# Placement of the early key-maximum, far-count and shift results in PSUM banks 0 and 7, their waits around tile K2, and the height of the projection-bias operand

A Trainium2 kernel in raw Bass, reviewed for correctness before it was run.

## The reference

~~~python
import numpy as np
import jax
import jax.numpy as jnp
def _softmax(x, axis=-1):
    return jax.nn.softmax(x, axis=axis)
def _gelu(x):
    return jax.nn.gelu(x, approximate=True)
def _silu(x):
    return jax.nn.silu(x)
def _sigmoid(x):
    return jax.nn.sigmoid(x)
def _layernorm(x, axis=-1, eps=1e-05):
    m = jnp.mean(x, axis=axis, keepdims=True)
    v = jnp.var(x, axis=axis, keepdims=True)
    return (x - m) / jnp.sqrt(v + eps)
def _scatter_add(tgt, idx, src, axis=0):
    return tgt.at[idx].add(src)
def _segment_sum(src, seg, n):
    return jax.ops.segment_sum(src, seg, n)
kernel_name = 'mk_gps_d1_gnn_r8_4f7cbd'
def setup_inputs(seed: int=0):
    np.random.seed(seed)
    _w = jnp.asarray
    def _rec_inputs():
        import jax
        import jax.numpy as jnp
        _gk = jax.random.key(seed)
        x = -8.776e-05 + 1 * jax.random.normal(jax.random.fold_in(_gk, 1), (6250, 256), jnp.float32)
        src = jax.random.randint(jax.random.fold_in(_gk, 2), (100000,), 0, 6250, jnp.int32)
        dst = jax.random.randint(jax.random.fold_in(_gk, 3), (100000,), 0, 6250, jnp.int32)
        _o = jnp.argsort(dst, stable=True)
        src = src[_o]
        dst = dst[_o]
        edge_type_16 = jax.random.randint(jax.random.fold_in(_gk, 12), (100000,), 0, 16, jnp.int32)
        edge_weight1 = jax.random.uniform(jax.random.fold_in(_gk, 13), (100000, 1), jnp.float32, 0.0, 0.999998)
        return (x, src, dst, edge_type_16, edge_weight1)
    x, src, dst, edge_type_16, edge_weight1 = _rec_inputs()
    def _L0_gnn_setup():
        import jax, jax.numpy as jnp
        import numpy as np
        N_NODES = 2500
        N_EDGES = 40000
        NUM_RELS = 16
        IN_FEAT = 256
        OUT_FEAT = 256
        key = jax.random.key(seed)
        k_h, k_w, k_n, k_s, k_d, k_r = jax.random.split(key, 6)
        h = jax.random.normal(k_h, (N_NODES, IN_FEAT), dtype=jnp.float32)
        weight = jax.random.normal(k_w, (NUM_RELS, IN_FEAT, OUT_FEAT), dtype=jnp.float32)
        norm = jax.random.uniform(k_n, (N_EDGES, 1), dtype=jnp.float32)
        src = jax.random.randint(k_s, (N_EDGES,), 0, N_NODES, dtype=jnp.int32)
        dst = jax.random.randint(k_d, (N_EDGES,), 0, N_NODES, dtype=jnp.int32)
        rel_type = jax.random.randint(k_r, (N_EDGES,), 0, NUM_RELS, dtype=jnp.int32)
        return {'h': h, 'weight': weight, 'norm': norm, 'src': src, 'dst': dst, 'rel_type': rel_type}
    _L0_gnn_all = _L0_gnn_setup()
    _L0_gnn_in = {k: v for k, v in _L0_gnn_all.items() if k in ('weight',)}
    del _L0_gnn_all
    def _L0_mix_setup():
        import jax, jax.numpy as jnp
        import numpy as np
        B, N, C, H = (8, 2048, 256, 8)
        D = C // H
        GH = C // 4
        key = jax.random.key(seed)
        ks = jax.random.split(key, 6)
        s = 0.02
        return {'x': jax.random.normal(ks[0], (B, N, C), dtype=jnp.float32), 'Wqkv': jax.random.normal(ks[1], (C, 3 * C), dtype=jnp.float32) * s, 'Wproj': jax.random.normal(ks[2], (C, C), dtype=jnp.float32) * s, 'bproj': jnp.zeros((C,), dtype=jnp.float32), 'ln_g': jnp.ones((C,), dtype=jnp.float32), 'ln_b': jnp.zeros((C,), dtype=jnp.float32), 'Wg1': jax.random.normal(ks[3], (C, GH), dtype=jnp.float32) * s, 'bg1': jnp.zeros((GH,), dtype=jnp.float32), 'Wg2': jax.random.normal(ks[4], (GH, C), dtype=jnp.float32) * s, 'bg2': jnp.zeros((C,), dtype=jnp.float32)}
    _L0_mix_all = _L0_mix_setup()
    _L0_mix_in = {k: v for k, v in _L0_mix_all.items() if k in ('Wqkv', 'Wproj', 'bproj', 'ln_g', 'ln_b', 'Wg1', 'bg1', 'Wg2', 'bg2')}
    del _L0_mix_all
    def _L0_ffn_setup():
        import jax, jax.numpy as jnp
        import numpy as np
        NUM_EXPERTS = 8
        TOP_K = 2
        B, S, D = (8, 1024, 256)
        def _moe(tokens, router_w, w1, b1, w2, b2):
            N = tokens.shape[0]
            E = router_w.shape[0]
            logits = tokens.astype(jnp.float32) @ router_w.astype(jnp.float32).T
            probs = jax.nn.softmax(logits, axis=-1)
            rw, re = jax.lax.top_k(probs, TOP_K)
            if TOP_K > 1:
                rw = rw / jnp.maximum(rw.sum(-1, keepdims=True), 1e-12)
            rw = rw.astype(tokens.dtype)
            combine = jnp.zeros((N, E), tokens.dtype).at[jnp.arange(N)[:, None], re].set(rw)
            out = tokens
            for e in range(E):
                h = jax.nn.gelu(tokens @ w1[e] + b1[e], approximate=False)
                y = h @ w2[e] + b2[e]
                out = out + combine[:, e:e + 1] * y
            return out
        key = jax.random.key(seed)
        ks = jax.random.split(key, 4)
        scale = 1.0 / np.sqrt(D).astype(np.float32)
        return {'input_embeddings': jax.random.normal(ks[0], (B, S, D), jnp.float32), 'router_w': jax.random.normal(ks[1], (NUM_EXPERTS, D), jnp.float32) * scale, 'w1': jax.random.normal(ks[2], (NUM_EXPERTS, D, D), jnp.float32) * scale, 'b1': jnp.zeros((NUM_EXPERTS, D), jnp.float32), 'w2': jax.random.normal(ks[3], (NUM_EXPERTS, D, D), jnp.float32) * scale, 'b2': jnp.zeros((NUM_EXPERTS, D), jnp.float32)}
    _L0_ffn_all = _L0_ffn_setup()
    _L0_ffn_in = {k: v for k, v in _L0_ffn_all.items() if k in ('router_w', 'w1', 'b1', 'w2', 'b2')}
    del _L0_ffn_all
    return {'x': x, 'src': src, 'dst': dst, 'edge_type_16': edge_type_16, 'edge_weight1': edge_weight1, 'L0_gnn_weight': _L0_gnn_in['weight'], 'L0_mix_Wqkv': _L0_mix_in['Wqkv'], 'L0_mix_Wproj': _L0_mix_in['Wproj'], 'L0_mix_bproj': _L0_mix_in['bproj'], 'L0_mix_ln_g': _L0_mix_in['ln_g'], 'L0_mix_ln_b': _L0_mix_in['ln_b'], 'L0_mix_Wg1': _L0_mix_in['Wg1'], 'L0_mix_bg1': _L0_mix_in['bg1'], 'L0_mix_Wg2': _L0_mix_in['Wg2'], 'L0_mix_bg2': _L0_mix_in['bg2'], 'L0_ffn_router_w': _L0_ffn_in['router_w'], 'L0_ffn_w1': _L0_ffn_in['w1'], 'L0_ffn_b1': _L0_ffn_in['b1'], 'L0_ffn_w2': _L0_ffn_in['w2'], 'L0_ffn_b2': _L0_ffn_in['b2']}
def reference(x, src, dst, edge_type_16, edge_weight1, L0_gnn_weight, L0_mix_Wqkv, L0_mix_Wproj, L0_mix_bproj, L0_mix_ln_g, L0_mix_ln_b, L0_mix_Wg1, L0_mix_bg1, L0_mix_Wg2, L0_mix_bg2, L0_ffn_router_w, L0_ffn_w1, L0_ffn_b1, L0_ffn_w2, L0_ffn_b2):
    import jax
    import jax.numpy as jnp
    def _L0_gnn_ref(h, weight, norm, src, dst, rel_type):
        import jax, jax.numpy as jnp
        import numpy as np
        N_NODES = 2500
        N_EDGES = 40000
        NUM_RELS = 16
        IN_FEAT = 256
        OUT_FEAT = 256
        transformed = jnp.einsum('ni,rio->rno', h, weight)
        msg = transformed[rel_type, src] * norm
        out = jax.ops.segment_sum(msg, dst, num_segments=h.shape[0])
        return out
    def _L0_mix_ref(x, Wqkv, Wproj, bproj, ln_g, ln_b, Wg1, bg1, Wg2, bg2):
        import jax, jax.numpy as jnp
        import numpy as np
        B, N, C, H = (8, 2048, 256, 8)
        D = C // H
        GH = C // 4
        b, n, c = x.shape
        h, d = (H, D)
        qkv = (x @ Wqkv).reshape(b, n, 3, h, d)
        q, k, v = (qkv[:, :, 0], qkv[:, :, 1], qkv[:, :, 2])
        k = jax.nn.softmax(k, axis=1)
        context = jnp.einsum('bnhd,bnhv->bhdv', k, v)
        out = jnp.einsum('bnhd,bhdv->bnhv', q, context).reshape(b, n, c)
        mu = jnp.mean(x, axis=-1, keepdims=True)
        var = jnp.var(x, axis=-1, keepdims=True)
        xn = (x - mu) * jax.lax.rsqrt(var + 1e-05) * ln_g + ln_b
        hgate = jax.nn.gelu(xn @ Wg1 + bg1, approximate=False)
        gate = jax.nn.sigmoid(hgate @ Wg2 + bg2)
        return out * gate @ Wproj + bproj
    def _L0_ffn_ref(input_embeddings, router_w, w1, b1, w2, b2):
        import jax, jax.numpy as jnp
        import numpy as np
        NUM_EXPERTS = 8
        TOP_K = 2
        B, S, D = (8, 1024, 256)
        def _moe(tokens, router_w, w1, b1, w2, b2):
            N = tokens.shape[0]
            E = router_w.shape[0]
            logits = tokens.astype(jnp.float32) @ router_w.astype(jnp.float32).T
            probs = jax.nn.softmax(logits, axis=-1)
            rw, re = jax.lax.top_k(probs, TOP_K)
            if TOP_K > 1:
                rw = rw / jnp.maximum(rw.sum(-1, keepdims=True), 1e-12)
            rw = rw.astype(tokens.dtype)
            combine = jnp.zeros((N, E), tokens.dtype).at[jnp.arange(N)[:, None], re].set(rw)
            out = tokens
            for e in range(E):
                h = jax.nn.gelu(tokens @ w1[e] + b1[e], approximate=False)
                y = h @ w2[e] + b2[e]
                out = out + combine[:, e:e + 1] * y
            return out
        b, s, d = input_embeddings.shape
        tokens = input_embeddings.reshape(b * s, d)
        return _moe(tokens, router_w, w1, b1, w2, b2).reshape(b, s, d)
    xn = _layernorm(x, axis=-1)
    x = x + _L0_gnn_ref(xn, L0_gnn_weight, edge_weight1, src, dst, edge_type_16) + _L0_mix_ref(xn[None], L0_mix_Wqkv, L0_mix_Wproj, L0_mix_bproj, L0_mix_ln_g, L0_mix_ln_b, L0_mix_Wg1, L0_mix_bg1, L0_mix_Wg2, L0_mix_bg2)[0]
    x = x + _L0_ffn_ref(_layernorm(x, axis=-1)[None], L0_ffn_router_w, L0_ffn_w1, L0_ffn_b1, L0_ffn_w2, L0_ffn_b2)[0]
    return x
_drawn_inputs = setup_inputs
def setup_inputs(seed=0):
    import zlib
    import numpy as np
    out = dict(_drawn_inputs(seed))
    spreads = {'L0_mix_bproj': (0.0, 0.8),
     'L0_mix_ln_g': (1.0, 0.6),
     'L0_mix_ln_b': (0.0, 0.8),
     'L0_mix_bg1': (0.0, 0.8),
     'L0_mix_bg2': (0.0, 0.8),
     'L0_ffn_b1': (0.0, 0.8),
     'L0_ffn_b2': (0.0, 2.0)}
    factors = {'L0_mix_Wqkv': 8.0,
     'L0_mix_Wproj': 8.0,
     'L0_mix_Wg1': 8.0,
     'L0_mix_Wg2': 8.0,
     'L0_ffn_router_w': 4.879,
     'L0_ffn_w1': 4.852,
     'L0_ffn_w2': 4.367}
    for name, (base, spread) in spreads.items():
        noise = np.random.default_rng([zlib.crc32(name.encode()), seed]).standard_normal(out[name].shape)
        drawn = base * np.exp(spread * noise) if base else spread * noise
        out[name] = jnp.asarray(drawn.astype(out[name].dtype))
    for name, factor in factors.items():
        out[name] = (out[name] * factor).astype(out[name].dtype)
    return out
~~~

## The kernel before

This version passed the check below.

Parts that the change does not touch are left out, as marked.

~~~python
import itertools
import math
from contextlib import ExitStack
import concourse.bass as bass
from concourse import mybir
ALU = mybir.AluOpType
ACT = mybir.ActivationFunctionType
AX = mybir.AxisListType
F32 = mybir.dt.float32
F32R = mybir.dt.float32r
I32 = mybir.dt.int32
U32 = mybir.dt.uint32
P = 128
EPS = 1e-5
HI, LO = 0, 1
PASSES = ((HI, HI), (LO, HI), (HI, LO))
class Tally:
    def __init__(self, sem):
        self.sem, self.n = sem, 0
    def inc(self, instruction):
        instruction.then_inc(self.sem, 1)
        self.n = self.n + 1
# ... lines 23 to 25 left out
def gps_layer(nc, x, src, dst, rel, norm, Wr, Wqkv, Wproj, bproj, ln_g, ln_b, Wg1, bg1, Wg2, bg2,
              router_w, w1, b1, w2, b2, out):
    N, C = x.shape
    E = src.shape[0]
    R = Wr.shape[0]
    X = router_w.shape[0]
    G = Wg1.shape[1]
    NT = -(-N // P)
    TAIL = N - (NT - 1) * P
    NP = NT // 2
    CC = C // P
    HEAD = C // 8
    NB = P // HEAD
    EPT = 16
    SUP = 4
    ROOTS, FIRST_ROOTS = (7, 1), (6, 0)
    EARLY = 3
    CUT = 3
    PART = (CUT, 2)
    WIN = P
    STEP = 64
    PIECES = 4
    SHIFT = 4
    TAIL_GROUPS = 6
    ER = 99
    EB = 8
    ET = ER * EB
    EROW = EB * P
    K2 = 24
    KNOWN = 22
    LIMIT = KNOWN * P * R
    BIAS_FROM = K2 + K2 // 2
    ROWS = 4
    STAGES = 10
    EDGE_AT = 5
    PAD_DST = -100000
    XW = C + 1
    KVW = C + XW
    KEPT = K2
    HELD = 4
    REST = NT - KEPT - HELD
    GROUPS = -(-REST // 7)
    WC = 4
    AHEAD = 2 * X
    BEGUN = 1
    FAR = 1 << 19
    SLOTS = 7
    RING = 16
    GAP = 1264
    CW = 32
    BP_LO = 32
# ... lines 77 to 79 left out
    table = nc.dram_tensor("table", [NT * P * R, C], F32).ap()
    kv_d = nc.dram_tensor("kv_d", [NT, P, KVW], F32).ap()
    xt_d = nc.dram_tensor("xt_d", [NT, P, 2 * C], F32).ap()
    hg_d = nc.dram_tensor("hg_d", [NT, 2 * G, P], F32).ap()
    dsl_d = nc.dram_tensor("dsl_d", [P, ET], F32).ap()
    gi_d = nc.dram_tensor("gi_d", [P, ET], I32).ap()
    gnn_d = nc.dram_tensor("gnn_d", [NT * P, C], F32).ap()
    ctx = ExitStack()
    with ctx:
        def sb(name, shape, dt, where=ctx):
            return where.enter_context(nc.sbuf_tensor(name, shape, dt))
        def sem(name):
            return ctx.enter_context(nc.semaphore(name))
# ... lines 93 to 102 left out
        nrm = sb("nrm", [P, ET], F32)
        ident = sb("ident", [P, P], F32)
        ones = sb("ones", [P, P], F32R)
        dbl = sb("dbl", [P, 2 * P], F32)
        kmax = sb("kmax", [P, C], F32)
        wgh = sb("wgh", [2 * G, C], F32R)
        wgl = sb("wgl", [2 * G, C], F32R)
        cols = sb("cols", [P, 32], F32)
        rwt = sb("rwt", [P, CC, X], F32)
        rwh = sb("rwh", [P, CC, 2, X], F32R)
        b2h = sb("b2h", [3 * CW, C], F32R)
        iota8 = sb("iota8", [P, X], F32)
        small = sb("small", [P, 160], F32)
        smallu = sb("smallu", [P, 2, X], U32)
        flag = sb("flag", [1, 1], I32)
        wqt = sb("wqt", [P, CC, C], F32)
        wv = sb("wv", [P, CC, C], F32)
        loq = sb("loq", [P, ER], I32)
        idxa = sb("idxa", [P, 2 * ROWS * EARLY], I32)
        mva = sb("mva", [P, NT, 2], F32)
        rstda = sb("rstda", [P, NT], F32)
        s2a = sb("s2a", [P, NT], F32)
        with ExitStack() as one:
            xt = [sb(f"xt{b}", [P, 2, CC, P], F32R, one) for b in range(2)]
            kvs = [sb(f"kvs{b}", [P, KVW], F32, one) for b in range(HELD)]
            wkg = sb("wkg", [P, 2, CC, C + G], F32R, one)
            hgn = sb("hgn", [P, 3, G], F32, one)
            hgt = [sb(f"hgt{b}", [2 * G, P], F32R, one) for b in range(2)]
            bpb = sb("bpb", [P, C], F32, one)
            g1b = sb("g1b", [P, G], F32, one)
            lnbb = sb("lnbb", [P, CC, P], F32, one)
            bp2 = sb("bp2", [BP_LO + 1, C], F32R, one)
            with ExitStack() as start:
                pad = sb("pad", [P, GAP + SLOTS * KVW], F32, start)
            with ExitStack() as early:
                mh_a = sb("mh_a", [P, 2 * EARLY, C], F32R, early)
                ml_a = sb("ml_a", [P, 2 * EARLY, C], F32R, early)
                sel_a = sb("sel_a", [P, 2 * EARLY, P], F32R, early)
                sk = sb("sk", [P, 2, KVW], F32, early)
            sb("gap", [P, GAP], F32, one)
            slot = sb("slot", [P, SLOTS, KVW], F32, one)
        two = ctx.enter_context(ExitStack())
        ctxbd = sb("ctxbd", [P, CC, P], F32, two)
        dg = sb("dg", [P, C], F32, two)
        mh = sb("mh", [P, 2 * CUT, C], F32R, two)
        ml = sb("ml", [P, 2 * CUT, C], F32R, two)
        sel = sb("sel", [P, 2 * CUT, P], F32R, two)
        scr = sb("scr", [P, 1216], F32, two)
        xtp = sb("xtp", [P, 2, 2 * C], F32R, two)
        hgp = sb("hgp", [2 * G, 2, P], F32R, two)
        idxcur = sb("idxcur", [P, 4 * (EB - EARLY)], I32, two)
        ht = [sb(f"ht{b}", [P, 2, CC, 2 * P], F32R, two) for b in range(2)]
        tt = sb("tt", [P, 2, CC, 2 * P], F32R, two)
        c3 = sb("c3", [P, 2, 3, CW], F32R, two)
        ct = sb("ct", [3 * CW, 2 * P], F32R, two)
        bank = [ctx.enter_context(nc.psum_tensor(f"bank{b}", [P, 512], F32)) for b in range(8)]
# ... lines 159 to 189 left out
        kept3 = kept.rearrange("p (c w) -> p c w", c=CC)
        kmb1 = lnbb[:].rearrange("p c n -> p (c n)")
        dg1 = sk[:, 1, 0:C]
        kcol1, fade, kden = small[:, 44:46], small[:, 46:48], small[:, 48:50]
        ring_a = rs[:, 0:ROWS * EARLY * C].rearrange("p (j c) -> p j c", c=C)
        g3 = gidx[:].rearrange("p (q j) -> p q j", j=EB)
# ... lines 196 to 225 left out
        rden = small[:, 24:26]
        cnt = small[:, 26:27]
        dlt = small[:, 28:30]
        th = small[:, 30:32]
# ... lines 230 to 248 left out
        rel_in = [sem(f"rel_in{n}") for n in range(4)]
        flag_ready = sem("flag_ready")
        raw_in = [sem(f"raw_in{b}") for b in range(2)]
        x_in = sem("x_in")
# ... lines 253 to 360 left out
        ALL_ADDS = 3 * NT
# ... lines 362 to 393 left out
        def _(sp):
# ... lines 395 to 432 left out
            def load_kept(k, i):
                if at(k, K2 + 1):
                    for b in range(2):
                        sp.wait_ge(kv_st[b], 16 * KEPT // 2)
                    sp.wait_ge(k1_pe, 2)
                else:
                    sp.wait_ge(ctx1_mm, 2 * early_pair(k, i))
# ... lines 440 to 485 left out
            load_chunk(4)
            sp.wait_ge(k1_dve, 6)
            load_chunk(5)
            for n in range(4, 6):
# ... lines 490 to 501 left out
        def _(pool):
            def load_x(i):
# ... lines 504 to 509 left out
                elif i == NP:
                    pool.dma_start(xres[0:TAIL, NT - 1, :], x[(NT - 1) * P:N, :]).then_inc(x_in, 16)
            pool.memset(ident[:], 0.0).then_inc(consts, 1)
            pool.memset(halves(ones[:]), 1.0).then_inc(consts, 1)
            pool.wait_ge(consts, 2)
            pool.affine_select(out=ident[:], in_=ident[:], compare_op=ALU.not_equal, fill=1.0, base=0,
# ... lines 516 to 608 left out
            def heads():
# ... lines 610 to 615 left out
                pool.affine_select(out=by_head, in_=by_head, compare_op=ALU.is_ge, fill=0.0, base=HEAD - 1,
                                   pattern=[[0, CC], [HEAD, NB], [0, HEAD]], channel_multiplier=-1).then_inc(consts, 1)
            pool.wait_ge(flag_ready, 1)
            far = pool.value_load(flag[0:1, 0:1], min_val=0, max_val=NT * P * R)
            first_phase_over(pool)
# ... lines 621 to 625 left out
            with pool.If(far > 0):
# ... lines 627 to 638 left out
                with pool.Fori(0, ET) as t:
# ... lines 640 to 642 left out
                    pool.indirect_dma_start(stg[:, 0, :], None, table,
                                            bass.IndirectOffsetOnAxis(ap=f_i[:, 0:1], axis=0),
                                            bounds_check=NT * P * R - 1, oob_is_err=False).then_inc(far_in, 16)
                    pool.wait_ge(far_dst, t + 1)
                    apart(pool)
                    pool.indirect_dma_start(stg[:, 1, :], None, gnn_d,
                                            bass.IndirectOffsetOnAxis(ap=f_i[:, 1:2], axis=0),
                                            bounds_check=NT * P - 1, oob_is_err=False).then_inc(far_in, 16)
                    pool.wait_ge(far_sum, t + 1)
                    apart(pool)
                    pool.indirect_dma_start(gnn_d, bass.IndirectOffsetOnAxis(ap=f_i[:, 2:3], axis=0),
                                            stg[:, 2, :], None,
                                            bounds_check=NT * P - 1, oob_is_err=False).then_inc(far_st, 16)
                    pool.wait_ge(far_st, 16 * t + 16)
                with pool.Fori(0, NT) as k:
# ... lines 658 to 695 left out
        def _(act):
# ... lines 697 to 737 left out
            def gate_high(k, i, b):
# ... lines 739 to 742 left out
                act.copy(hgt[b][:], bank[2][:, 0:P]).then_inc(hgt_hi, 1)
            def tile_act(k, i, b, nxt, rows=(), begin=False):
                if 1 in rows:
                    early_high(k, i, b, 1)
# ... lines 747 to 844 left out
            first_phase_over(act)
            act.wait_ge(k1_dve, 5)
            act.activation(fade, fade, ACT.Exp).then_inc(k1_exp, 1)
            def MSGS(i, s, groups):
                if s >= groups:
                    return
                S = 8 * i + s
# ... lines 852 to 900 left out
            def LAYER1(p, nt, e):
                T = X * p + e
# ... lines 903 to 912 left out
            def slot_of(i, s, groups, p1, n1, p2, n2):
# ... lines 914 to 917 left out
                in_slot(i, s, groups, p1, n1, p2, n2, MSGS=MSGS, GATE_ACT=GATE_ACT, GATE_HI=GATE_HI, NORM=NORM,
                        TURN_HI=TURN_HI, WEIGHT=WEIGHT, COMB_HI=COMB_HI, COMBT_ACT=COMBT_ACT, LAYER1=LAYER1)
# ... lines 920 to 925 left out
        def _(dve):
# ... lines 927 to 1051 left out
            def outside(n):
# ... lines 1053 to 1065 left out
                elif n == 4:
                    pt.link(dve, dve.tensor_reduce(cnt, mask, AX.X, ALU.add))
                    pt.link(dve, dve.tensor_tensor(dsl3, d3, loq3, ALU.add))
                elif n == 5:
# ... lines 1070 to 1080 left out
            def bias_rows():
                dve.wait_ge(bp_in, 16)
                dve.memset(halves(bp2[:]), 0.0).then_inc(late_lo, 1)
                dve.wait_ge(late_lo, 2)
                for row in (0, BP_LO):
                    dve.tensor_copy(bp2[row:row + 1, :], bpb[row:row + 1, :]).then_inc(late_lo, 1)
                dve.wait_ge(late_lo, 4)
                dve.tensor_tensor(bp2[BP_LO:BP_LO + 1, :], bpb[BP_LO:BP_LO + 1, :], halves(bp2[BP_LO:BP_LO + 1, :]),
                                  ALU.subtract).then_inc(late_lo, 1)
            def ahead(k, step):
# ... lines 1091 to 1146 left out
            def shifts_kept(k, i):
                for h in range(2):
                    dve.wait_ge(sk_in[h], 16 * early_pair(k, i))
                    dve.tensor_tensor(sk[:, h, 0:C], sk[:, h, 0:C], kmb1, ALU.subtract).then_inc(k1_shift, 1)
            def turned_low(k, b):
                dve.wait_ge(hgt_hi, k + 1)
                dve.tensor_tensor(hgt[b][G:2 * G, :], bank[2][G:2 * G, 0:P], halves(hgt[b][G:2 * G, :]),
                                  ALU.subtract).then_inc(hgt_cp, 1)
            def tile_dve(k, i, b, tall, nxt, rows=(), begin=False):
                plain = not late_tile(k)
                if 1 in rows:
                    early_prepare(k, i, b, 1)
                if at(k, 0):
                    dve.wait_ge(hg_mm, 1)
                    gates = bank[2][:, 0:G]
                else:
                    dve.wait_ge(kv_mm, k + 1)
                    gates = bank[1][:, C:C + G]
                keeps = late_tile(k) and b == 1 and not at(k, K2 + 1)
                if plain:
                    dve.wait_ge(s2_ready, k + 1)
                if not isinstance(k, int) or k > 0:
                    dve.wait_ge(hg_act, k)
                dve.scalar_tensor_tensor(out=hgn[:, 0, :], in0=gates, scalar=s2a[:, bass.ds(k, 1)], in1=g1b[:],
                                         op0=ALU.mult, op1=ALU.add).then_inc(hg_pre, 1)
                if keeps:
                    keep_contexts(k, i, 0)
                if nxt:
                    layer_norm(*nxt)
                if plain:
                    ahead(k, 0)
                if 0 in rows:
                    early_add(k, i, b, 0)
                if at(k, K2):
                    dve.wait_ge(k1_pe, 2)
                    dve.tensor_copy(kmb1, bank[7][:, 0:C]).then_inc(k1_dve, 1)
                    dve.wait_ge(k1_dve, 4)
                if 2 in rows:
                    early_prepare(k, i, b, 2)
                table_out(k, 1)
                if 1 in rows:
                    early_add(k, i, b, 1)
                if keeps:
                    keep_contexts(k, i, 1)
                if 3 in rows:
                    early_prepare(k, i, b, 3)
                table_out(k, 3)
                if plain:
                    ahead(k, 1)
                if nxt:
                    xt_low(nxt[0], nxt[2])
                if late_tile(k) and b == 0 and not at(k, K2):
                    shifts_kept(k, i)
                dve.wait_ge(kv_cp, k + 1)
                if not isinstance(k, int) or k > 0:
                    dve.wait_ge(kmax_up, k)
                dve.tensor_tensor(kmax[0:tall], kmax[0:tall], own(k, b)[0:tall, 0:C], ALU.max).then_inc(kmax_up, 1)
                if plain:
                    turned_low(k, b)
                if plain and 1 <= k <= STAGES:
                    partition_move(k - 1)
                if 2 in rows:
                    early_add(k, i, b, 2)
                if begin or rows and nxt:
                    early_prepare(*nxt, 0)
                table_out(k, 5)
                if plain:
                    ahead(k, 2)
                else:
                    turned_low(k, b)
                if 3 in rows:
                    early_add(k, i, b, 3)
                table_out(k, 7)
                if plain:
                    ahead(k, 3)
                if at(k, K2 - 1):
                    dve.memset(kept, 0.0).then_inc(ctx1_add, 1)
                    dve.wait_ge(k1_pe, 1)
                    dve.tensor_copy(flag[:], bank[0][0:1, C:C + 1]).then_inc(flag_ready, 1)
                    dve.tensor_reduce(kcol1, bank[0][:, 0:C].rearrange("p (c n) -> p c n", c=CC), AX.X,
                                      ALU.max).then_inc(k1_dve, 1)
                    dve.wait_ge(k1_dve, 1)
                    for c in range(CC):
                        dve.tensor_scalar(dg1[:, c * P:(c + 1) * P], ident[:], kcol1[:, c:c + 1], None,
                                          ALU.mult).then_inc(k1_dve, 1)
            stats_of(0, 0)
            dve.memset(dst_r, PAD_DST)
            normalise(0, 0, 0)
            key_value_low()
            xt_low(0, 0)
            stats_of(1, 1)
            dve.memset(norm_r, 0.0).then_inc(cleared, 1)
            dve.memset(halves(b2h[:]), 0.0).then_inc(cleared, 1)
            dve.wait_ge(cleared, 3)
            split_lo(0)
            columns_of_vectors()
            gate_low()
            split_lo(1)
            for k in range(K2):
                tile_dve(k, k // 2, k % 2, P, (k + 1, (k + 1) // 2, (k + 1) % 2), begin=(k == K2 - 1))
            rows = range(ROWS)
            tile_dve(K2, K2 // 2, 0, P, (K2 + 1, K2 // 2, 1), rows)
            tile_dve(K2 + 1, K2 // 2, 1, P, (K2 + 2, K2 // 2 + 1, 0), rows)
            for i in range(K2 // 2 + 1, NP - 1):
# ... lines 1251 to 1254 left out
            tile_dve(NT - 1, NP, 0, TAIL, None, early_rows(NT - 1))
            dve.wait_ge(flag_ready, 1)
            far = dve.value_load(flag[0:1, 0:1], min_val=0, max_val=NT * P * R)
            first_phase_over(dve)
            dve.wait_ge(setup_pe, 4)
            ch.link(dve, dve.tensor_reduce(kcol, bank[2][:, 0:C].rearrange("p (c n) -> p c n", c=CC), AX.X, ALU.max))
            for c in range(CC):
                ins = dve.tensor_scalar(dg[:, c * P:(c + 1) * P], ident[:], kcol[:, c:c + 1], None, ALU.mult)
                ins.then_inc(k_shift_diag, 1)
            dve.wait_ge(kmb_mm, 1)
            ch.link(dve, dve.tensor_copy(dg[:], bank[1][:, 0:C]))
            dve.tensor_tensor(fade, kcol1, kcol, ALU.subtract).then_inc(k1_dve, 1)
            keep_contexts(NT - 1, NP, 0, 7)
            keep_contexts(NT - 1, NP, 1, 3)
# ... lines 1269 to 1277 left out
            def fade_kept():
# ... lines 1279 to 1282 left out
                ch.link(dve, dve.tensor_tensor(kden.unsqueeze(2), kept3[:, :, C:XW], fade.unsqueeze(2), ALU.mult))
                dve.sem_inc(k1_dve, 1)
            with dve.If(far > 0):
                dve.wait_ge(far_init, 3)
                dve.wait_ge(far_ld, 16 * (NT + 2))
                fch = Tally(dve_chain)
                with dve.Fori(0, ET) as t:
# ... lines 1290 to 1292 left out
                    dve.tensor_copy(f_i[:, 1:2], dcol).then_inc(far_dst, 1)
                    dve.tensor_scalar(f_turn, halves(ones[:]), dcol, None, ALU.mult).then_inc(far_turn, 1)
                    dve.wait_ge(far_row, t + 1)
                    fch.link(dve, dve.tensor_scalar(f_same, bank[6][:, 0:P], dcol, None, ALU.is_equal))
                    fch.link(dve, dve.tensor_tensor(f_turn, f_same, f_low, ALU.mult))
                    fch.link(dve, dve.tensor_reduce(f_dup, f_turn, AX.X, ALU.add))
                    dve.scalar_tensor_tensor(out=f_i[:, 2:3], in0=f_dup, scalar=float(FAR), in1=dcol,
                                             op0=ALU.mult, op1=ALU.add).then_inc(far_uniq, 1)
# ... lines 1301 to 1313 left out
            def SELECT(i, s, groups):
                if s >= groups:
                    return
                S = 8 * i + s
# ... lines 1318 to 1467 left out
            def slot_of(i, s, groups, p1, n1, p2, n2):
# ... lines 1469 to 1473 left out
                in_slot(i, s, groups, p1, n1, p2, n2, SELECT=SELECT, MSGS=MSGS, WINDOW=WINDOW, LAST_WINDOW=LAST_WINDOW, GATE=GATE,
                        GATE_LOW=GATE_LOW, STATS=STATS, MEAN=MEAN, TURN_LOW=TURN_LOW, TOP=TOP, COMB=COMB, COMB_LOW=COMB_LOW,
# ... lines 1476 to 1490 left out
        def _(pe):
            def vectors_turn():
                pe.wait_ge(vec_in, 7 * 16)
                pe.transpose(bank[7][:, 0:22], vrow[0:22, :], ident[0:22, 0:22])
                for c in range(CC):
                    mm = pe.transpose(bank[7][:, 32 + c * X:32 + (c + 1) * X], rwr[:, c * P:(c + 1) * P],
                                      ident[0:X, 0:X])
                mm.then_inc(setup_pe, 1)
            def gate_bias():
                pe.wait_ge(dve_chain, WG1_READY)
                for c in range(CC):
                    pe.matmul(bank[5][:, 0:G], lnbb[:, c, :], wg1_raw[:, c, :], start=(c == 0), stop=False)
                pe.matmul(bank[5][:, 0:G], halves(ones[0:1, :]), bg1r, start=False, stop=True).then_inc(setup_pe, 1)
            def query_turn():
                pe.wait_ge(mixw_in, 32)
                for c in range(CC):
                    for d in range(CC):
                        mm = pe.transpose(bank[0][:, c * C + d * P:c * C + (d + 1) * P],
                                          wq_raw[:, d, c * P:(c + 1) * P], ident[:])
                mm.then_inc(setup_pe, 1)
            def three(dst, stat, mov, k0=0, chunks=CC):
# ... lines 1512 to 1517 left out
            def turn(k, b):
# ... lines 1519 to 1522 left out
                for c in range(CC):
                    mm = pe.transpose(bank[1][:, c * P:(c + 1) * P], own(k, b)[:, C + c * P:C + (c + 1) * P], ident[:])
                mm.then_inc(xt_psum, 1)
            def relations(k, b, j):
                if j >= 4 or not isinstance(k, int) or k > 0:
                    last, m = (k, j - 4) if j >= 4 else (k - 1, j + 4)
                    pe.wait_ge(*copied(last, m))
                if isinstance(k, int) and k == 0:
                    pe.wait_ge(w_lo, j // 2 + 1)
                w = 2 * (j % 2)
                three(bank[3 + j % 4][:], lambda a, c: xt[b][:, a, c, :],
                      lambda h, c: wreg[:, h, j // 2, c, w:w + 2, :].rearrange("p r o -> p (r o)")).then_inc(gnn_mm, 1)
            def columns(w):
                pe.wait_ge(part, 3 * STAGES)
                if w:
                    pe.wait_ge(cols_dve, 2 * w)
                for j in range(EB):
                    mm = pe.transpose(bank[7 * (j // 4)][:, (j % 4) * ER:(j % 4 + 1) * ER],
                                      words[0][:, w * EROW + j * P:w * EROW + (j + 1) * P], ident[0:ER, 0:ER])
                mm.then_inc(cols_pe, 1)
            def early_sums(k, i, b, r, biased):
                q = early_row(k, i, b, r)
                if r >= 2 or not isinstance(k, int) or k > K2:
                    pe.wait_ge(add_a, early_adds(k, i, b, r) - 3)
                pe.wait_ge(selected_a, q + 1)
                if biased:
                    pe.wait_ge(late_lo, 5)
                    pe.matmul(bank[7][:, 0:C], ones[0:BP_LO + 1, :], bp2[:], start=True, stop=False)
                for j in range(EARLY):
                    m = (r % 2) * EARLY + j
                    pe.wait_ge(lo_a, EARLY * q + j + 1)
                    pe.matmul(bank[7 * (r % 2)][:, 0:C], sel_a[:, m, :], mh_a[:, m, :], start=(j == 0 and not biased), stop=False)
                    mm = pe.matmul(bank[7 * (r % 2)][:, 0:C], sel_a[:, m, :], ml_a[:, m, :], start=False,
                                   stop=(j == EARLY - 1))
                mm.then_inc(sum_a, 1)
            def contexts_kept(k, i, c, to=2):
                n = early_pair(k, i)
                pe.wait_ge(k1_exp, 2 * n)
                if to == 2:
                    pe.wait_ge(ctx1_add, 2 * n + (c - 1))
                for h in range(2):
                    mm = pe.matmul(bank[to][:, P:P + XW], sk[:, h, c * P:(c + 1) * P], sk[:, h, C:KVW],
                                   start=(h == 0), stop=(h == 1))
                mm.then_inc(ctx1_mm, 1)
            def tile_pe(k, i, b, nxt, rows=(), bias=False):
                pe.wait_ge(xt_lo, k + 1)
                wide = C if at(k, 0) else C + G
                three(bank[1][:, 0:wide], lambda a, c: xt[b][:, a, c, :],
                      lambda h, c: wkg[:, h, c, 0:wide]).then_inc(kv_mm, 1)
                if isinstance(k, int) and k == 0:
                    vectors_turn()
                    for j in range(2):
                        relations(k, b, j)
                    gate_bias()
                    pe.wait_ge(dve_chain, MIXW_READY)
                    three(bank[2][:, 0:G], lambda a, c: xt[b][:, a, c, :],
                          lambda h, c: wkg[:, h, c, C:C + G]).then_inc(hg_mm, 1)
                keeps = late_tile(k) and b == 1 and not at(k, K2 + 1)
                turns_at = 5 if late_tile(k) else 3
                if not late_tile(k) and k > 0:
                    pe.wait_ge(hgt_cp, k)
                if at(k, K2):
                    pe.wait_ge(k1_dve, 1 + CC)
                    pe.matmul(bank[7][:, 0:C], halves(ones[:]), dg1, start=True, stop=True).then_inc(k1_pe, 1)
                if isinstance(k, int) and STAGES < k <= STAGES + 3:
                    columns(k - STAGES - 1)
                for j in range(8):
                    if late_tile(k) and j == 1:
                        pe.wait_ge(hgt_cp, k)
                    if keeps and j in (1, 3):
                        contexts_kept(k, i, j // 2)
                    if j % 2 == 0 and j // 2 in rows:
                        if at(k, K2) and j == 0:
                            pe.wait_ge(k1_dve, 1)
                        if at(k, K2) and j == 2:
                            pe.wait_ge(k1_dve, 2 + CC)
                        early_sums(k, i, b, j // 2, bias and j // 2 % 2 == 1)
                    if at(k, K2 - 1) and j == 7:
                        pe.wait_ge(kmax_up, K2)
                        pe.matmul(bank[0][0:1, C:C + 1], cnt, halves(ones[:, 0:1]), start=True, stop=True)
                        for c in range(CC):
                            mm = pe.transpose(bank[0][:, c * P:(c + 1) * P], kmax[:, c * P:(c + 1) * P], ident[:])
                        mm.then_inc(k1_pe, 1)
                    if not isinstance(k, int) or k > 0 or j >= 2:
                        relations(k, b, j)
                    if j == 3 and nxt:
                        turn(*nxt)
                    if j == turns_at:
                        pe.wait_ge(hg_act, k + 1)
                        if keeps:
                            pe.wait_ge(ctx1_add, 2 * early_pair(k, i) + 1)
                        apart(pe)
                        pe.transpose(bank[2][:, 0:P], hgn[:, 1:3, :].rearrange("p a g -> p (a g)"),
                                     ident[:]).then_inc(hgt_psum, 1)
            pe.wait_ge(consts, 9)
            turn(0, 0)
            for k in range(K2):
                tile_pe(k, k // 2, k % 2, (k + 1, (k + 1) % 2))
                if k == 0:
                    query_turn()
            rows = range(ROWS)
            tile_pe(K2, K2 // 2, 0, (K2 + 1, 1), rows)
            tile_pe(K2 + 1, K2 // 2, 1, (K2 + 2, 0), rows)
            for first, last, bias in ((K2 // 2 + 1, BIAS_FROM // 2, False), (BIAS_FROM // 2, NP - 1, True)):
                for i in range(first, last):
                    tile_pe(2 * i, i, 0, (2 * i + 1, 1), rows, bias)
                    tile_pe(2 * i + 1, i, 1, (2 * i + 2, 0), rows, bias)
            tile_pe(NT - 3, NP - 1, 0, (NT - 2, 1), rows, True)
            tile_pe(NT - 2, NP - 1, 1, (NT - 1, 0), rows, True)
            tile_pe(NT - 1, NP, 0, None, early_rows(NT - 1), True)
            pe.wait_ge(flag_ready, 1)
            far = pe.value_load(flag[0:1, 0:1], min_val=0, max_val=NT * P * R)
            pe.wait_ge(kmax_up, NT)
            pe.wait_ge(hgt_cp, NT)
            for c in range(CC):
                mm = pe.transpose(bank[2][:, c * P:(c + 1) * P], kmax[:, c * P:(c + 1) * P], ident[:])
            mm.then_inc(setup_pe, 1)
            pe.wait_ge(k_shift_diag, 2)
            pe.matmul(bank[1][:, 0:C], halves(ones[:]), dg[:], start=True, stop=True).then_inc(kmb_mm, 1)
            pe.wait_ge(add_a, ALL_ADDS)
            contexts_kept(NT - 1, NP, 0, 7)
            pe.wait_ge(tbl_act, 4 * NT - 1)
            contexts_kept(NT - 1, NP, 1, 3)
            def held_contexts():
                for b in range(HELD):
                    pe.wait_ge(k_exp, b + 1)
                    rows = TAIL if b == HELD - 1 else P
                    for c in range(CC):
                        mm = pe.matmul(bank[2 + c][:, 0:XW], kvs[b][0:rows, c * P:(c + 1) * P], kvs[b][0:rows, C:KVW],
                                       start=(b == 0), stop=False)
                    mm.then_inc(ctx_mm, 1)
            def contexts(part):
                rows = rows_of(part)
                pe.wait_ge(k_exp, HELD + part + 1)
                for n in range(*span_of(part)):
                    for c in range(CC):
                        mm = pe.matmul(bank[2 + c][:, 0:XW], rows[:, n, c * P:(c + 1) * P], rows[:, n, C:KVW],
                                       start=False, stop=(group(group_of(part))[n] == NT - HELD - 1))
                    mm.then_inc(ctx_mm, 1)
            def context_turn():
                pe.wait_ge(ctx_done, CC)
                for c in range(CC):
                    for d in range(CC):
                        mm = pe.transpose(bank[4][:, d * C + c * P:d * C + (c + 1) * P], faded[:, c, d * P:(d + 1) * P],
                                          ident[:])
                mm.then_inc(setup_pe, 1)
            def context_values():
# ... lines 1670 to 1676 left out
            def query_context():
                pe.wait_ge(ctx_done, 2 * CC + 1)
                for d in range(CC):
                    for c in range(CC):
                        mm = pe.matmul(bank[4][:, d * C + c * P:d * C + (c + 1) * P], wqt[:, c, d * P:(d + 1) * P],
                                       ctxbd[:, c, :], start=True, stop=True)
                mm.then_inc(setup_pe, 1)
            def SUMS(i, s, groups):
                if s >= groups:
                    return
                S = 8 * i + s
# ... lines 1688 to 1692 left out
                for j in range(PART[s % 2]):
# ... lines 1694 to 1699 left out
                    pe.wait_ge(msg_lo, done + j + 1 - 4 * (EB - EARLY) * WHOLE)
                    pe.matmul(bank[u % 2][:, 0:C], sel[:, m, :], mh[:, m, :], start=(s % 2 == 0 and j == 0), stop=False)
                    mm = pe.matmul(bank[u % 2][:, 0:C], sel[:, m, :], ml[:, m, :], start=False,
                                   stop=(s % 2 == 1 and j == PART[1] - 1))
                mm.then_inc(edge_mm, 1)
# ... lines 1705 to 1713 left out
            def GATES(p, nt):
# ... lines 1715 to 1717 left out
                for v in range(CC):
                    pe.matmul(bank[5][:, v * 256:v * 256 + n], wgh[:, v * P:(v + 1) * P],
                              hgp[:, 0:nt, :].rearrange("p a n -> p (a n)"), start=True, stop=False)
                    mm = pe.matmul(bank[5][:, v * 256:v * 256 + n], wgl[:, v * P:(v + 1) * P],
                                   hgp[:, 0:nt, :].rearrange("p a n -> p (a n)"), start=False, stop=True)
                mm.then_inc(gate_mm, 1)
            def PROJ(p, nt):
# ... lines 1725 to 1729 left out
            def TURN(p, nt):
                pe.wait_ge(tn_act, 2 * p + nt)
                for a in range(nt):
                    for c in range(CC):
                        mm = pe.transpose(bank[5][:, c * 256 + a * P:c * 256 + (a + 1) * P],
                                          tn[:, a, c * P:(c + 1) * P], ident[:])
                mm.then_inc(tt_mm, 1)
            def LOGIT(p, nt):
                pe.wait_ge(tt_lo, p + 1)
                for a in range(nt):
                    at = a * 2 * X
                    for c in range(CC):
                        pe.matmul(bank[5][:, at:at + 2 * X], tt[:, HI, c, a * P:(a + 1) * P],
                                  rwh[:, c].rearrange("p h e -> p (h e)"), start=(c == 0), stop=False)
                    for c in range(CC):
                        mm = pe.matmul(bank[5][:, at:at + X], tt[:, LO, c, a * P:(a + 1) * P], rwh[:, c, HI, :],
                                       start=False, stop=(c == CC - 1))
                mm.then_inc(logit_mm, 1)
            def COMBT(p, nt):
# ... lines 1749 to 1781 left out
            def slot_of(i, s, groups, p1, n1, p2, n2):
# ... lines 1783 to 1789 left out
                in_slot(i, s, groups, p1, n1, p2, n2, SUMS=SUMS, OUT=OUT, GATES=GATES, PROJ=PROJ, TURN=TURN,
                        LOGIT=LOGIT, COMBT=COMBT, BIAS2=BIAS2, LAYER1=LAYER1, LAYER2=LAYER2)
# ... lines 1792 to 1799 left out
            with pe.If(far > 0):
                with pe.Fori(0, ET) as t:
                    pe.wait_ge(far_turn, t + 1)
                    pe.transpose(bank[6][:, 0:P], f_turn, ident[:]).then_inc(far_row, 1)
                    pe.wait_ge(far_msg, t + 1)
                    pe.matmul(bank[7][:, 0:C], f_same, stg[:, 3, :], start=True, stop=True).then_inc(far_mm, 1)
            pe.wait_ge(add_a, ALL_ADDS)
            run(slot_of, NP, TAIL_GROUPS)
WG1_READY = 10
MIXW_READY = WG1_READY + 1
FAR_MASKED = 30 + 8
PARTS_OF_SLOT = {0: (0, 1), 1: (2,), 2: (3,), 3: (4,), 4: (5,)}
SPLITS = ((0, 7), (1, 0), (1, 2), (1, 3))
SPLITS_LOW = ((0, 7), (1, 0), (1, 4), (1, 5))
WHOLE = 2
SLOTS_OF_PAIR = (
# ... lines 1816 to 1854 left out
_INS = ['x', 'src', 'dst', 'edge_type_16', 'edge_weight1', 'L0_gnn_weight', 'L0_mix_Wqkv', 'L0_mix_Wproj',
        'L0_mix_bproj', 'L0_mix_ln_g', 'L0_mix_ln_b', 'L0_mix_Wg1', 'L0_mix_bg1', 'L0_mix_Wg2', 'L0_mix_bg2',
        'L0_ffn_router_w', 'L0_ffn_w1', 'L0_ffn_b1', 'L0_ffn_w2', 'L0_ffn_b2']
def kernel(**inputs):
# ... lines 1859 to 1864 left out
    for name in _INS:
        a = _np.ascontiguousarray(inputs[name])
        arrays[f"in_{name}"] = a
        args.append(nc.dram_tensor(f"in_{name}", a.shape, _mybir.dt.from_np(a.dtype), kind="ExternalInput").ap())
    args.append(nc.dram_tensor("out_x", inputs["x"].shape, _mybir.dt.float32, kind="ExternalOutput").ap())
# ... lines 1870 to 1873 left out
~~~

## The change

Around tiles K2-1 and K2 the first-phase key maximum, the far-edge count and the broadcast key shift share banks 0 and 7 with the early edge sums. The change puts these three results in the upper half of the banks (columns C to 2C), which the edge sums do not use. The tensor engine can then start the edge sums of tile K2 without waiting for the vector engine's `k1_dve` counts, the shift matmul moves to j == 5, and its evacuation moves to the end of the tile. The bias operand `bp2` grows to 128 zero-padded rows, so the bias matmul contracts over the full array.

~~~diff
--- before.py
+++ after.py
@@ -130,9 +130,9 @@
             hgt = [sb(f"hgt{b}", [2 * G, P], F32R, one) for b in range(2)]
             bpb = sb("bpb", [P, C], F32, one)
             g1b = sb("g1b", [P, G], F32, one)
             lnbb = sb("lnbb", [P, CC, P], F32, one)
-            bp2 = sb("bp2", [BP_LO + 1, C], F32R, one)
+            bp2 = sb("bp2", [P, C], F32R, one)
             with ExitStack() as start:
                 pad = sb("pad", [P, GAP + SLOTS * KVW], F32, start)
             with ExitStack() as early:
                 mh_a = sb("mh_a", [P, 2 * EARLY, C], F32R, early)
@@ -1176,12 +1176,8 @@
                 if plain:
                     ahead(k, 0)
                 if 0 in rows:
                     early_add(k, i, b, 0)
-                if at(k, K2):
-                    dve.wait_ge(k1_pe, 2)
-                    dve.tensor_copy(kmb1, bank[7][:, 0:C]).then_inc(k1_dve, 1)
-                    dve.wait_ge(k1_dve, 4)
                 if 2 in rows:
                     early_prepare(k, i, b, 2)
                 table_out(k, 1)
                 if 1 in rows:
@@ -1216,15 +1212,19 @@
                     turned_low(k, b)
                 if 3 in rows:
                     early_add(k, i, b, 3)
                 table_out(k, 7)
+                if at(k, K2):
+                    dve.wait_ge(k1_pe, 2)
+                    dve.tensor_copy(kmb1, bank[7][:, C:2 * C]).then_inc(k1_dve, 1)
+                    dve.wait_ge(k1_dve, 4)
                 if plain:
                     ahead(k, 3)
                 if at(k, K2 - 1):
                     dve.memset(kept, 0.0).then_inc(ctx1_add, 1)
                     dve.wait_ge(k1_pe, 1)
-                    dve.tensor_copy(flag[:], bank[0][0:1, C:C + 1]).then_inc(flag_ready, 1)
-                    dve.tensor_reduce(kcol1, bank[0][:, 0:C].rearrange("p (c n) -> p c n", c=CC), AX.X,
+                    dve.tensor_copy(flag[:], bank[7][0:1, C:C + 1]).then_inc(flag_ready, 1)
+                    dve.tensor_reduce(kcol1, bank[0][:, C:2 * C].rearrange("p (c n) -> p c n", c=CC), AX.X,
                                       ALU.max).then_inc(k1_dve, 1)
                     dve.wait_ge(k1_dve, 1)
                     for c in range(CC):
                         dve.tensor_scalar(dg1[:, c * P:(c + 1) * P], ident[:], kcol1[:, c:c + 1], None,
@@ -1546,9 +1546,9 @@
                     pe.wait_ge(add_a, early_adds(k, i, b, r) - 3)
                 pe.wait_ge(selected_a, q + 1)
                 if biased:
                     pe.wait_ge(late_lo, 5)
-                    pe.matmul(bank[7][:, 0:C], ones[0:BP_LO + 1, :], bp2[:], start=True, stop=False)
+                    pe.matmul(bank[7][:, 0:C], ones[:], bp2[:], start=True, stop=False)
                 for j in range(EARLY):
                     m = (r % 2) * EARLY + j
                     pe.wait_ge(lo_a, EARLY * q + j + 1)
                     pe.matmul(bank[7 * (r % 2)][:, 0:C], sel_a[:, m, :], mh_a[:, m, :], start=(j == 0 and not biased), stop=False)
@@ -1580,30 +1580,26 @@
                 keeps = late_tile(k) and b == 1 and not at(k, K2 + 1)
                 turns_at = 5 if late_tile(k) else 3
                 if not late_tile(k) and k > 0:
                     pe.wait_ge(hgt_cp, k)
-                if at(k, K2):
-                    pe.wait_ge(k1_dve, 1 + CC)
-                    pe.matmul(bank[7][:, 0:C], halves(ones[:]), dg1, start=True, stop=True).then_inc(k1_pe, 1)
                 if isinstance(k, int) and STAGES < k <= STAGES + 3:
                     columns(k - STAGES - 1)
                 for j in range(8):
                     if late_tile(k) and j == 1:
                         pe.wait_ge(hgt_cp, k)
                     if keeps and j in (1, 3):
                         contexts_kept(k, i, j // 2)
                     if j % 2 == 0 and j // 2 in rows:
-                        if at(k, K2) and j == 0:
-                            pe.wait_ge(k1_dve, 1)
-                        if at(k, K2) and j == 2:
-                            pe.wait_ge(k1_dve, 2 + CC)
                         early_sums(k, i, b, j // 2, bias and j // 2 % 2 == 1)
                     if at(k, K2 - 1) and j == 7:
                         pe.wait_ge(kmax_up, K2)
-                        pe.matmul(bank[0][0:1, C:C + 1], cnt, halves(ones[:, 0:1]), start=True, stop=True)
+                        pe.matmul(bank[7][0:1, C:C + 1], cnt, halves(ones[:, 0:1]), start=True, stop=True)
                         for c in range(CC):
-                            mm = pe.transpose(bank[0][:, c * P:(c + 1) * P], kmax[:, c * P:(c + 1) * P], ident[:])
+                            mm = pe.transpose(bank[0][:, C + c * P:C + (c + 1) * P], kmax[:, c * P:(c + 1) * P], ident[:])
                         mm.then_inc(k1_pe, 1)
+                    if at(k, K2) and j == 5:
+                        pe.wait_ge(k1_dve, 1 + CC)
+                        pe.matmul(bank[7][:, C:2 * C], halves(ones[:]), dg1, start=True, stop=True).then_inc(k1_pe, 1)
                     if not isinstance(k, int) or k > 0 or j >= 2:
                         relations(k, b, j)
                     if j == 3 and nxt:
                         turn(*nxt)
~~~

## The check

The check is the build for the chip, then a run in the instruction-level simulator with its race detector on. The run must end, and the outputs must be finite and agree with the reference within bounds. The ways it can end:

A. it passes
B. a data race: two accesses to the same memory (SBUF, PSUM or DRAM) that nothing orders, a PSUM bank conflict among them
C. a semaphore race: a wait that different increments can meet, or an increment or clear that is not ordered with a wait and can change what the wait sees
D. deadlock or hang: instructions wait on each other for ever, whether the build finds the cycle, the simulator stops, or the run times out
E. NaN or inf turns up in an output or on the way
F. wrong values: finite, but they differ from the reference by more than the check allows
G. a read of memory that was never written or still holds another tile's data, or an access out of bounds
H. the build refuses the kernel: no space, an operand or instruction that the hardware rules do not allow, or a check of the builder such as low-precision accumulation
I. the chip stops the program with an error

## The review, before the run

Sizes: N=6250, C=256, NT=49, K2=24. One bank is 512 fp32, so columns 0:C and C:2C are two halves of the same bank.

**Bank 0, tile 23 into tile 24 (least trusted).**
- At j == 7 of tile 23, PE transposes `kmax` into `bank[0][:, C + c * P:...]` and raises k1_pe to 1.
- DVE reads it last in `tile_dve(23)`: `table_out(k, 7)`, the `kept` memset, `wait_ge(k1_pe, 1)`, the flag copy, then `tensor_reduce(kcol1, bank[0][:, C:2 * C]...)`, which raises k1_dve to 1.
- PE's next write to bank 0 is `early_sums` row 0 of tile 24, into `bank[0][:, 0:C]`. The old code held it with `pe.wait_ge(k1_dve, 1)`; that line is gone.
- The visible waits before it are xt_lo ≥ 25, selected_a ≥ 1 and lo_a ≥ 1..3. `xt_low` and `early_prepare(*nxt, 0)` both come earlier in `tile_dve(23)` than the reduce. The add_a wait is skipped for r=0 at K2, and hgt_cp is awaited only at j == 1.
- No visible wait orders the DVE read of bank 0 with the PE write to bank 0. The columns are disjoint, but bank and partitions are the same. The Trainium skill's PSUM page says two engines on one bank and quadrant collide even at disjoint columns.
- The times are close. The reduce comes after `table_out(23, 7)`, which presumably needs PE's last relation matmuls of tile 23. PE then has only the six key/gate matmuls before the edge sum.

**Bank 7, tile 24.**
- The shift matmul at j == 5 writes `bank[7][:, C:2 * C]` after k1_dve ≥ 3, a count reached in tile 23.
- Edge row 1 was summed into `bank[7][:, 0:C]` at j == 2. DVE reads it in `early_add(k, i, b, 1)`.
- At j == 4 PE waits for `early_adds(...) - 3`, which covers row 0 only. Row 1's add is awaited at j == 6. `early_prepare` for row 2 precedes `early_add` 1 on DVE, so its semaphores prove nothing about that read.
- This is a second unordered PE write against a DVE read in one bank.

**How the kernel treats this elsewhere.** Before transposing into `bank[2][:, 0:P]` at j == 5, PE waits for `ctx1_add`, whose reader uses columns P:P+XW. That wait matters only at bank level. The changed code drops that discipline.

**Checked and found safe**
- The shift's reader comes after `early_add` 3, so after edge row 3. The next bank 7 write is row 1 of tile 25, and its selection follows the copy in DVE order.
- The flag copy from bank 7 precedes the reduce and the `dg1` writes on DVE. PE's shift matmul waits k1_dve ≥ 3, and row 1 of tile 24 is prepared after `tile_dve(23)`.
- k1_dve still counts reduce 1, diagonals 2 and 3, copy 4. k1_pe still counts 1 then 2.
- No cycle found: PE's j == 5 wait was met in tile 23, and DVE's late k1_pe ≥ 2 wait blocks nothing PE needs first. `load_kept` still waits k1_pe ≥ 2 before overwriting `dg1` in `sk`.
- `kmb1` is first used by `shifts_kept` at tile 26.
- Written bits: every early edge group on banks 0 and 7 opens and closes inside one `early_sums`. A later start clears bits, not the finished data in the other half.
- `bp2`: `memset(halves(bp2[:]), 0.0)` now clears 128 rows; rows 0 and 32 are then filled. `ones` is full height, so the sum is still high plus low. Per-partition SBUF bytes do not change.
- Columns end at 512, so every write stays inside one bank.

Chances: A 18%, B 72%, C 2%, D 2%, E 1%, F 2%, G 1%, H 1%, I 1%.
Forecast: B.

## The result

The version failed with a data race.

~~~text
PsumBankConflict: PSUM bank conflict (core 0): DVE READ(bank0) and the earlier PE WRITE(bank0) both use PSUM bank 0, partitions 0-31, and nothing orders them: the earlier instruction is PE instruction #1425 and engine DVE is only synchronized with PE instructions through #1413. Two engines may not access one 2048-byte PSUM bank within the same 32-partition quadrant at the same time, reads included and whether or not their bytes overlap (here partitions 0-127 on PE and 0-127 on DVE): the bank is one single-ported RAM per partition and the hardware does not arbitrate. On trn2 the NEFF runs to completion and NRT reports TRAINIUM_NC_ERROR_TYPE_PSUM_COLLISION (NRT_EXEC_COMPLETED_WITH_ERR, code 1004), a colliding read can return corrupted data and a colliding Activation or DVE write is mostly dropped; measured for every pairing of a PE write, an Activation read or write and a DVE read or write in one block, clean across quadrants and across banks. Order the two with a semaphore wait, or put them on different banks. (neuron-cc's scheduler fences such pairs, in a pass concourse does not run; Tile serializes the accesses to each PSUM bank.)
Prior Instruction I-18863 :  PE Matmult out=[dt.float32@bank0_set:[[512, 128], [1, 256]]] in=[dt.float32r@ml_a_set+512:[[1536, 128], [1, 256]], dt.float32r@sel_a_set+256:[[768, 128], [1, 128]]] start_tensor_calc=False stop_tensor_calc=True tile_size=(128, 128) tile_position=(0, 0)  update:S[sum_a]++1
Current Instruction I-10847 : DVE TensorReduce out=[dt.float32@small_set+44:[[160, 128], [1, 2]]] in=[dt.float32@bank0_set+256:[[512, 128], [128, 2], [1, 128]]] op=AluOpType.max axis=AxisListType.X  update:S[kept_dve]++1
~~~

## The repair

A later version passed the same check. Against the failing version:

~~~diff
--- before.py
+++ after.py
@@ -1209,27 +1209,27 @@
                 if plain:
                     ahead(k, 2)
                 else:
                     turned_low(k, b)
                 if 3 in rows:
                     early_add(k, i, b, 3)
                 table_out(k, 7)
                 if at(k, K2):
                     dve.wait_ge(k1_pe, 2)
-                    dve.tensor_copy(kmb1, bank[7][:, C:2 * C]).then_inc(k1_dve, 1)
+                    dve.tensor_copy(kmb1, bank[2][:, P:P + C]).then_inc(k1_dve, 1)
                     dve.wait_ge(k1_dve, 4)
                 if plain:
                     ahead(k, 3)
                 if at(k, K2 - 1):
                     dve.memset(kept, 0.0).then_inc(ctx1_add, 1)
                     dve.wait_ge(k1_pe, 1)
-                    dve.tensor_copy(flag[:], bank[7][0:1, C:C + 1]).then_inc(flag_ready, 1)
-                    dve.tensor_reduce(kcol1, bank[0][:, C:2 * C].rearrange("p (c n) -> p c n", c=CC), AX.X,
+                    dve.tensor_copy(flag[:], bank[2][0:1, 400:401]).then_inc(flag_ready, 1)
+                    dve.tensor_reduce(kcol1, bank[2][:, P:P + C].rearrange("p (c n) -> p c n", c=CC), AX.X,
                                       ALU.max).then_inc(k1_dve, 1)
                     dve.wait_ge(k1_dve, 1)
                     for c in range(CC):
                         dve.tensor_scalar(dg1[:, c * P:(c + 1) * P], ident[:], kcol1[:, c:c + 1], None,
                                           ALU.mult).then_inc(k1_dve, 1)
             stats_of(0, 0)
             dve.memset(dst_r, PAD_DST)
             normalise(0, 0, 0)
             key_value_low()
@@ -1580,31 +1580,34 @@
                 keeps = late_tile(k) and b == 1 and not at(k, K2 + 1)
                 turns_at = 5 if late_tile(k) else 3
                 if not late_tile(k) and k > 0:
                     pe.wait_ge(hgt_cp, k)
                 if isinstance(k, int) and STAGES < k <= STAGES + 3:
                     columns(k - STAGES - 1)
                 for j in range(8):
                     if late_tile(k) and j == 1:
                         pe.wait_ge(hgt_cp, k)
+                    if at(k, K2 + 1) and j == 1:
+                        pe.wait_ge(k1_dve, 2 + CC)
                     if keeps and j in (1, 3):
                         contexts_kept(k, i, j // 2)
                     if j % 2 == 0 and j // 2 in rows:
                         early_sums(k, i, b, j // 2, bias and j // 2 % 2 == 1)
                     if at(k, K2 - 1) and j == 7:
                         pe.wait_ge(kmax_up, K2)
-                        pe.matmul(bank[7][0:1, C:C + 1], cnt, halves(ones[:, 0:1]), start=True, stop=True)
+                        pe.wait_ge(hgt_cp, K2)
+                        pe.matmul(bank[2][0:1, 400:401], cnt, halves(ones[:, 0:1]), start=True, stop=True)
                         for c in range(CC):
-                            mm = pe.transpose(bank[0][:, C + c * P:C + (c + 1) * P], kmax[:, c * P:(c + 1) * P], ident[:])
+                            mm = pe.transpose(bank[2][:, P + c * P:P + (c + 1) * P], kmax[:, c * P:(c + 1) * P], ident[:])
                         mm.then_inc(k1_pe, 1)
                     if at(k, K2) and j == 5:
                         pe.wait_ge(k1_dve, 1 + CC)
-                        pe.matmul(bank[7][:, C:2 * C], halves(ones[:]), dg1, start=True, stop=True).then_inc(k1_pe, 1)
+                        pe.matmul(bank[2][:, P:P + C], halves(ones[:]), dg1, start=True, stop=True).then_inc(k1_pe, 1)
                     if not isinstance(k, int) or k > 0 or j >= 2:
                         relations(k, b, j)
                     if j == 3 and nxt:
                         turn(*nxt)
                     if j == turns_at:
                         pe.wait_ge(hg_act, k + 1)
                         if keeps:
                             pe.wait_ge(ctx1_add, 2 * early_pair(k, i) + 1)
                         apart(pe)
~~~

## Which parts matter

Each of these was run through the same check:

- the repair without its part at lines 1589 to 1589 (from `if keeps and j in (1, 3):`) of the failing version: passed the check
- only the part of the repair at lines 1225 to 1226 (from `dve.tensor_copy(flag[:], bank[7][0:1, C:C + 1]).then_inc(flag_ready, 1`) of the failing version: read memory that it had not written, or went out of bounds ("RuntimeError: Attempt to read data for psum tensor bank2 (id: 3) accessed memory that's uninitialized")
- the repair without its part at lines 1218 to 1218 (from `dve.tensor_copy(kmb1, bank[7][:, C:2 * C]).then_inc(k1_dve, 1)`) of the failing version: read memory that it had not written, or went out of bounds ("RuntimeError: Attempt to read data for psum tensor bank7 (id: 8) accessed memory that's partially uninitialized")
- the repair without its part at lines 1595 to 1597 (from `pe.matmul(bank[7][0:1, C:C + 1], cnt, halves(ones[:, 0:1]), start=True`) of the failing version: read memory that it had not written, or went out of bounds ("RuntimeError: Attempt to read data for psum tensor bank2 (id: 3) accessed memory that's uninitialized")
- the repair without its part at lines 1601 to 1601 (from `pe.matmul(bank[7][:, C:2 * C], halves(ones[:]), dg1, start=True, stop=`) of the failing version: failed with a data race ("PsumBankConflict: PSUM bank conflict (core 0): PE WRITE(bank7) and the earlier DVE READ(bank7) both use PSUM bank 7, partitions 0-31, and nothing orders them: the earlier instruction is DVE instruction #474 and engine PE is only synchronized with DVE instructions through #472. Two engines may not access one 2048-byte PSUM bank within the same 32-partition quadrant at the same time, reads included and whether or not their bytes overlap (here partitions 0-127 on DVE and 0-127 on PE): the bank is one single-ported RAM per partition and the hardware does not")
- only the part of the repair at lines 1218 to 1218 (from `dve.tensor_copy(kmb1, bank[7][:, C:2 * C]).then_inc(k1_dve, 1)`) of the failing version: failed with a data race, as before

## Why

**The fault.** In tile K2 (24) the old kernel ordered the reader of bank 0 with the next PE writer by two waits before row 0's edge sum: `pe.wait_ge(k1_dve, 1 + CC)` before the shift matmul, and `pe.wait_ge(k1_dve, 1)` at j == 0, which the first already implied. The change moves the first to j == 5, deletes the second, and moves the key maximum to columns C:2C of the same bank. A different half is still the same bank and the same partitions, so the order was still needed.

**Identifying the pair.** The DVE instruction reads `bank0_set+256` as `[128, 2], [1, 128]` and writes `small_set+44`, two columns. That is `tensor_reduce(kcol1, bank[0][:, C:2 * C]...)` at the end of `tile_dve(23)`.

The PE instruction reads `ml_a_set+512` and `sel_a_set+256`, so m = 512/256 = 256/128 = 2. With m = (r % 2) * 3 + j this is j = 2 of an even row. It stops its group and raises `sum_a`. Row 2 of tile 24 needs `early_prepare(k, i, b, 2)`, which DVE issues after the reduce, so the row is row 0 of tile 24.

**Order of events.**
- At j == 7 of tile 23, PE transposes `kmax` into bank 0 and raises k1_pe to 1.
- PE then issues `relations(23, 7)`, the key/gate matmuls of tile 24 and the six matmuls of row 0.
- Row 0's visible waits are xt_lo, selected_a and lo_a. Row 0 is prepared by `early_prepare(*nxt, 0)`, which stands before the reduce in `tile_dve(23)`.
- DVE's `wait_ge(k1_pe, 1)` covers nothing on PE after the transposes, so nothing places the reduce before or after PE #1425.

DVE is synchronised through #1413, twelve instructions earlier. If `three` issues six matmuls and waits are not counted, that is the end of `relations(23, 7)`, plausibly reached through `table_out(k, 7)`. Both bodies are left out, so this is an inference.

**A second fault.** The run of the repair without its line 1601 leaves the shift matmul in `bank[7][:, C:2 * C]`. It fails on a bank 7 PE write against an earlier DVE read. The only difference from the passing repair is that matmul's bank, so it is the writer. The reader is not printed. `early_add(k, i, b, 1)` fits if the `add_a` wait at j == 4 covers only an earlier row's add; `early_adds` is left out, so this is an inference. The failing version has this pair too, but stopped earlier.

**What the repair does.** It moves the count, the maximum and the shift to bank 2, with their readers.
- Lines 1595–1597 with 1225–1226 remove the reported conflict: row 0 writes bank 0, and the reduce no longer reads it.
- Lines 1601 and 1218 remove the bank 7 conflict.

Readers and writers have to move together. Moving the readers of the count and maximum without their writers, or the shift's writer without its reader, gave reads of unwritten PSUM. The repair without line 1601, where the shift's reader moved and its writer did not, stopped on the bank 7 conflict instead.

The use of bank 2 is ordered. `pe.wait_ge(hgt_cp, K2)` follows the gate readers of tile 23. `pe.wait_ge(k1_dve, 1 + CC)` puts the reduce before the shift matmul. On DVE, `turned_low(k, b)` waits for ACT's copy before `kmb1` is copied. This is a cure, not a silencing. The `hgt_cp` wait was never run apart from its block.

The added wait `pe.wait_ge(k1_dve, 2 + CC)` at tile K2 + 1 is not needed for the check: the repair passed without it. PE's `wait_ge(hg_act, k + 1)` at j == 5 probably already follows the copy, because DVE writes that tile's `hgn` after it. The ACT side is left out.

The taller `bp2` and `ones[:]` have nothing to do with the fault; the repair keeps them. Restoring the `k1_dve` wait at j == 0 and adding a wait for row 1's add before the shift might also work (not run).

## On a chip

Yes, if the two accesses overlap in time. The Trainium skill's PSUM page reports that a TensorE write against a VectorE read of one bank and quadrant, even at disjoint columns, ends with status 1004 and mostly returns wrong data to the reader, here `kcol1`. How often these two would overlap on a chip is not shown.

## The review in hindsight

The review forecast B and named the exact pair. The deciding step was to ask what the deleted `pe.wait_ge(k1_dve, 1)` had protected, list the remaining waits before row 0, and find that "`early_prepare(*nxt, 0)`" stands before the reduce in DVE order. It then refused to take disjoint columns as separation: "The columns are disjoint, but bank and partitions are the same."

It described the read as coming first and the write after. The simulator met them the other way round, which is the same unordered pair.

Its second suspicion, the shift matmul at j == 5 against row 1's `early_add` in bank 7, is borne out by the run of the repair without line 1601. The writer follows from that run. The reader remains the review's reading of the code, since the message does not name it.

Its remark that PE already waits at bank level before writing bank 2 pointed to the right rule, and the repair uses that bank. The items it closed, `bp2` and the semaphore counts, were not contradicted by any run. One point was incomplete: it credited the old order to the deleted line alone, while the wait for `1 + CC` before the old shift matmul also held row 0 back, and the change moved that wait to j == 5.

## What to carry to other kernels

When a change moves a PSUM result to other columns of the same bank and drops a wait, treat the wait as still needed, because engines collide by bank and 32-partition quadrant and not by address. For each removed or moved wait, list the other engine's last access to the bank and look for a remaining wait that covers it. A semaphore raised earlier in the reader's program order does not cover a read that comes later. When a matmul moves to a new place in the loop, repeat this for every other user of its bank, since a second conflict can hide behind the first.
